# A change to a kernel

A Trainium2 kernel in raw Bass. Each change is traced through the code before it is run; then its result is given, and at the end why.

## The inputs

From the reference program:

~~~python
kernel_name = 'mk_vit_tower_d2_tok_img768_r4_ec25e6'
~~~

The reference program's inputs, by name, type and shape:

~~~text
x: float32 [16, 3, 96, 96]
L0_tok_ln1_g: float32 [768]
L0_tok_ln1_b: float32 [768]
L0_tok_W: float32 [768, 192]
L0_tok_b: float32 [192]
L0_tok_ln2_g: float32 [192]
L0_tok_ln2_b: float32 [192]
L0_tok_cls_token: float32 [192]
L0_tok_pos_embed: float32 [1, 37, 192]
L0_attn_log_slope: float32 [12]
L0_attn_Wq: float32 [192, 192]
L0_attn_Wk: float32 [192, 192]
L0_attn_Wv: float32 [192, 192]
L0_attn_Wo: float32 [192, 192]
L0_attn_Wg1: float32 [192, 16]
L0_attn_Wg2: float32 [16, 192]
L0_attn_ln_w: float32 [192]
L0_attn_ln_b: float32 [192]
L0_ffn_norm1_w: float32 [192]
L0_ffn_w_qkv: float32 [192, 1152]
L0_ffn_w_out: float32 [768, 192]
L0_ffn_norm2_w: float32 [192]
L0_ffn_w_router: float32 [192, 16]
L0_ffn_w_gate_up: float32 [16, 192, 768]
L0_ffn_w_down: float32 [16, 384, 192]
L1_attn_w_qkv: float32 [576, 192]
L1_attn_g_qkv: float32 [192]
L1_attn_w_proj: float32 [192, 192]
L1_attn_g_proj: float32 [192]
L1_ffn_gate_weight: float32 [8, 192]
L1_ffn_gate_bias: float32 [8]
L1_ffn_w1: float32 [8, 128, 192]
L1_ffn_w2: float32 [8, 192, 128]
L1_ffn_w3: float32 [8, 128, 192]
L1_ffn_sw1: float32 [128, 192]
L1_ffn_sw2: float32 [192, 128]
L1_ffn_sw3: float32 [128, 192]
~~~

## The kernel

This version passes the check below. Parts that the changes do not touch are left out, as marked.

~~~python
from contextlib import ExitStack
import numpy as np
import concourse.bass as bass
from concourse import mybir
ALU = mybir.AluOpType
ACT = mybir.ActivationFunctionType
AX = mybir.AxisListType
F32 = mybir.dt.float32
BF16 = mybir.dt.bfloat16
U32 = mybir.dt.uint32
IMAGES = 16
PATCHES = 36
SEQ = PATCHES + 1
PER_TILE = 3
ROWS = PER_TILE * SEQ
TILES = -(-IMAGES // PER_TILE)
GROUP = 3
GROUPS = TILES // GROUP
COLS = GROUP * ROWS
# ... lines 20 to 26 left out
HEADS = 12
HD1 = E // HEADS
HD2 = 64
KV = 3
REP = HEADS // KV
# ... lines 32 to 35 left out
RING = 4
# ... lines 37 to 43 left out
CONST_PARTS = (("ident", 128), ("swap", 128), ("causal", ROWS), ("block", ROWS), ("ahead", ROWS),
# ... lines 45 to 72 left out
def vit_tower(nc, consts, patches, w_patch, ln1_gb, rows_e, pos_rows, cls_rows, slopes, wqk1, wv1, wo1, wg1, wg2,
              norm_cols, wqk2, wv2, wout2, wrouter0, w_gate_up, w_down, w_tern, g_tern, w_gate1, gate_bias,
              w13, w2, out):
    with ExitStack() as ctx:
        S = Semaphores(nc, ctx)
        def sb(name, shape, dt=F32):
            return ctx.enter_context(nc.sbuf_tensor(name, shape, dt))
# ... lines 80 to 104 left out
        ident = const("ident")
        ident_bf = sb("ident_bf", [128, 128], BF16)
        causal_bf = sb("causal_bf", [ROWS, ROWS], BF16)
# ... lines 108 to 153 left out
        PB = 3
        area_e = sb("area_e", [128, 2 * PB * HEADS * ROWS])
        p_buf = part(area_e, 0, ROWS, "s p n", s=PB, p=HEADS, n=ROWS)
        pt_buf = part(area_e, PB * HEADS * ROWS, ROWS, "s p n", s=PB, p=HEADS, n=ROWS)
# ... lines 158 to 173 left out
        qk2 = part(area_c, 0, 128, "m n", m=8, n=TILES * ROWS)
# ... lines 175 to 177 left out
        o2_t = patch_t
# ... lines 179 to 232 left out
        psum = [ctx.enter_context(nc.psum_tensor(f"slot{n}", [128, 2, 512], F32)) for n in range(RING)]
        def by_tile(slot, width=E, rows=ROWS):
            return slot[:].rearrange("p b (s x) -> p (b s) x", s=2)[0:rows, 0:GROUP, 0:width]
        def tile_cols(t):
            return slice(t * ROWS, (t + 1) * ROWS)
# ... lines 238 to 243 left out
        def on_tiles(ap, n=GROUP):
            return ap.unsqueeze(1).to_broadcast([ap.shape[0], n, ap.shape[1]])
        def along(ap, n):
            return ap.unsqueeze(2).to_broadcast([ap.shape[0], ap.shape[1], n])
        slot_of = {}
        ring = {"uses": 0, "freed": [[] for _ in range(RING)]}
        def take(pe, key, *freed_by):
            n = ring["uses"] % RING
            for s, value in ring["freed"][n]:
                pe.wait_ge(S[s], value)
            ring["freed"][n] = list(freed_by)
            ring["uses"] += 1
            slot_of[key] = psum[n]
            return psum[n]
# ... lines 258 to 269 left out
        def _(pe):
            mm, tr = nc.tensor.matmul, nc.tensor.transpose
            def rows_to_columns(src, g, key, ready, *freed_by):
                slot = take(pe, key, *freed_by)
                for i, t in enumerate(group_tiles(g)):
                    at = slice(i * ROWS, (i + 1) * ROWS)
                    tr(slot[:, 0, at], src[:, t, 0:128], ident[0:ROWS, 0:ROWS])
                    for half in range(2):
                        last = mm(slot[64 * half:64 * half + 64, 1, at], src[:, t, 128:E], ident[0:ROWS, 0:ROWS],
                                  start=True, stop=True)
                last.then_inc(S[ready], 1)
            def project_rows(lhs, w, g, key, ready, *freed_by):
                slot = take(pe, key, *freed_by)
                for i, t in enumerate(group_tiles(g)):
                    dst = by_tile(slot, w.shape[2])[:, i, :]
                    for c, rows in enumerate((128, E - 128)):
                        last = mm(dst, lhs[0:rows, c, tile_cols(t)], w[0:rows, c, :], start=(c == 0), stop=(c == 1))
                last.then_inc(S[ready], 1)
            def project_ints_rows(w, g, key, ready, *freed_by):
                slot = take(pe, key, *freed_by)
                for i, t in enumerate(group_tiles(g)):
                    for c in range(2):
                        last = mm(by_tile(slot, w.shape[2])[:, i, :], q_int_t[:, c, tile_cols(t)], w[:, c, :],
                                  start=(c == 0), stop=(c == 1))
                last.then_inc(S[ready], 1)
            def packed_pairs(pairs, columns):
                for outs, w in pairs:
                    for b in range(2):
                        mm(outs[b], w[:, b, :], columns[:, 0, :], start=True, stop=False, skip_group_check=True)
                for outs, w in pairs:
                    for b in range(2):
                        half = slice(64 * b, 64 * b + 64)
                        last = mm(outs[b], w[half, 2, :], columns[half, 1, :], start=False, stop=True,
                                  skip_group_check=True)
                return last
            pe.wait_ge(S["ident_loaded"], 16)
            for g in range(GROUPS):
                pe.wait_ge(S["patch_normed"], g + 1)
                for u in range(PCH // 2):
                    freed = ([("patch_t_dve", u + 1), ("patch_t_act", u + 1)] if g == 0
                             else [("patch_t_act", PCH // 2 + 2 * (u + 1))])
                    slot = take(pe, ("patch_t", g, u), *freed)
                    for b in range(2):
                        c = 2 * u + b
                        for i, t in enumerate(group_tiles(g)):
                            last = tr(slot[:, b, i * ROWS:(i + 1) * ROWS], patch_x[:, t, c * 128:(c + 1) * 128],
                                      ident[0:ROWS, 0:ROWS])
# ... lines 317 to 320 left out
                slot = take(pe, ("embed", g), ("embed_biased", g + 1))
                for i, t in enumerate(group_tiles(g)):
                    for c in range(PCH):
                        last = mm(by_tile(slot)[:, i, :], patch_t[:, c, tile_cols(t)], wp_sb[:, c, :],
# ... lines 325 to 328 left out
            for g in range(GROUPS):
# ... lines 330 to 333 left out
                for m in range(3):
                    slot = take(pe, ("qk1", g, m), ("qk1_silu", 3 * g + m + 1))
# ... lines 336 to 338 left out
                slot = take(pe, ("g1", g), ("g1_copied", g + 1))
                for c, rows in enumerate((128, 64)):
                    last = mm(slot[0:KH, 0, 0:COLS], wg1_sb[0:rows, c, :], x_t[0:rows, c, gcols(g)], start=(c == 0),
# ... lines 342 to 344 left out
                for u, parts in enumerate(((0, 1), (2,))):
                    slot = take(pe, ("gate1", g, u), ("gate1_tanh", 2 * g + u + 1))
                    for b, m in enumerate(parts):
                        last = mm(slot[:, b, 0:COLS], wg2_sb[:, m, :], g1_t[:, gcols(g)], start=True, stop=True)
                    last.then_inc(S["gate1_done"], 1)
            def energies(t):
                for jp in range(2):
                    slot = take(pe, ("energy", t, jp), ("energy_decayed", 2 * t + jp + 1))
                    for m in range(3):
                        for b in range(2):
                            r = 32 * (2 * jp + b)
                            last = mm(slot[0:ROWS, b, m * ROWS:(m + 1) * ROWS], qk1[r:r + 32, 1, m, tile_cols(t)],
                                      qk1[r:r + 32, 0, m, tile_cols(t)], start=True, stop=True)
                    last.then_inc(S["energy_done"], 1)
            def decay_values(t):
                slot = take(pe, ("decay_out", t), ("o1_gated", t + 1))
                pe.wait_ge(S["energy_decayed"], 2 * t + 2)
                for m in range(3):
                    for j in range(4):
                        at = t * E + (4 * m + j) * HD1
                        last = mm(slot[32 * j:32 * j + 32, 0, m * ROWS:(m + 1) * ROWS], v1_wide[:, at:at + 32],
                                  p_buf[:, t % PB, j * 3 + m, :], start=True, stop=True)
# ... lines 367 to 370 left out
            def keep_warm(times, bank=None):
                if bank is None:
                    n = ring["uses"] % RING
                    for s, value in ring["freed"][n]:
                        pe.wait_ge(S[s], value)
                    bank = psum[n][:, 0, :]
                for _ in range(times):
                    mm(bank, ident_bf[:], ident_bf[:].unsqueeze(1).to_broadcast([128, 4, 128]), start=True, stop=True)
            def project_out1(g):
                pe.wait_ge(S["o1_gated"], 3 * g + 3)
                slot = take(pe, ("attn1", g), ("attn1_normed", g + 1))
                for i, t in enumerate(group_tiles(g)):
                    for m in range(3):
                        last = mm(by_tile(slot)[:, i, :], o1_c[:, m, tile_cols(t)], wo1_sb[:, m, :],
                                  start=(m == 0), stop=(m == 2))
                last.then_inc(S["attn1_done"], 1)
            for t in range(TILES):
# ... lines 388 to 390 left out
                if t == GROUP + 2:
                    keep_warm(8, slot_of[("decay_out", t - 2)][:, 1, :])
                energies(t)
                if t:
                    decay_values(t - 1)
            keep_warm(20, slot_of[("decay_out", TILES - 2)][:, 1, :])
            decay_values(TILES - 1)
            pe.wait_ge(S["w_attn2_loaded"], 64)
            def project_qk2(g, u):
                n = 4 * g + u
                slot = take(pe, ("qk2", g, u), ("qk2_raw", n + 1))
                packed_pairs([((slot[:, 0, 0:COLS], slot[:, 1, 0:COLS]), wqk2_sb[:, u])],
                             x_t[:, :, gcols(g)]).then_inc(S["qk2_done"], 1)
            def swap_qk2(g, u):
                n = 4 * g + u
                pe.wait_ge(S["qk2_raw"], n + 1)
                slot = take(pe, ("swap", g, u), ("qk2_sin", n + 1))
                for b in range(2):
                    last = mm(slot[:, b, 0:COLS], const("swap"), raw[:, n % 2, b, :], start=True, stop=True)
                last.then_inc(S["qk2_swapped"], 1)
            for g in range(GROUPS):
                pe.wait_ge(S["x_normed"], 2 + g + 1)
                rows_to_columns(xn, g, ("x1_t", g), "x_turned", ("x_t_ready", 2 + g + 1))
                if g == 0:
                    project_out1(1)
                pe.wait_ge(S["x_t_ready"], 2 + g + 1)
                for u in range(4):
                    project_qk2(g, u)
                    if u:
                        swap_qk2(g, u - 1)
# ... lines 421 to 447 stand in the diff
                    last.then_inc(S["probs_turned"], 1)
# ... lines 449 to 455 stand in the diff
                        last = mm(slot[64 * half:64 * half + 64, b, 0:heads * ROWS], v2[:, t, kv, :],
                                  pt_buf[:, t % PB, first:first + heads, :], start=True, stop=True)
                last.then_inc(S["attended"], 1)
            def project_out2(g):
                pe.wait_ge(S["o2_t_ready"], 3 * g + 3)
                slot = take(pe, ("attn2", g), ("hh_ready", g + 1))
                for i, t in enumerate(group_tiles(g)):
                    for c in range(6):
                        last = mm(by_tile(slot)[:, i, :], o2_t[:, c, tile_cols(t)], wout2_sb[:, c, :],
                                  start=(c == 0), stop=(c == 5))
                last.then_inc(S["attn2_done"], 1)
# ... lines 467 to 483 stand in the diff
                rows_to_columns(hh, g, ("m_t", g), "x_turned", ("m_t_ready", g + 1))
# ... lines 485 to 492 stand in the diff
            project_out2(1)
            router_logits(0)
            turn_moe_rows(1)
            keep_warm(4)
            router_logits(1)
            def feed_up(n, w, columns):
                for part in range(2):
                    take(pe, ("ff", n, part), ("ff_silu" if part == 0 else "ff_hidden", n + 1))
                gate, up = slot_of[("ff", n, 0)], slot_of[("ff", n, 1)]
                for g in range(GROUPS):
                    for part, slot in enumerate((gate, up)):
                        mm(slot[:, g, 0:live_cols(g)], w[:, part, :], columns[:, 0, gcols(g, live_cols(g))],
                           start=True, stop=False, skip_group_check=True)
                for g in range(GROUPS):
                    for part, slot in enumerate((gate, up)):
                        half = slice(64 * part, 64 * part + 64)
                        last = mm(slot[:, g, 0:live_cols(g)], w[half, 2, :], columns[half, 1, gcols(g, live_cols(g))],
                                  start=False, stop=True, skip_group_check=True)
                last.then_inc(S["ff_up"], 2)
            def feed_down(n, down, pieces, hidden_after):
                for g in range(GROUPS):
                    slot = take(pe, ("down", n, g), ("ff_added", GROUPS * n + g + 1))
                    pe.wait_ge(S["ff_hidden"], hidden_after)
                    for i, t in enumerate(group_tiles(g)):
                        rows = min(ROWS, TOKENS - t * ROWS)
                        for c in range(pieces):
                            last = mm(by_tile(slot, rows=rows)[:, i, :], hid[:, n % 2, c, t * ROWS:t * ROWS + rows],
                                      down[:, c, :], start=(c == 0), stop=(c == pieces - 1))
                    last.then_inc(S["ff_down"], 1)
            keep_warm(9)
            pe.wait_ge(S["hot_ready"], 1)
            slot = take(pe, "ranks", ("ranks_used", 1))
            mm(slot[0:ROWS, 0, 0:(TILES + 1) * EXPERTS0], before_bf[0:ROWS, 0:ROWS], hot_bf[:], start=True, stop=False)
            for t in range(TILES):
                rows = min(ROWS, TOKENS - t * ROWS)
                last = mm(slot[0:ROWS, 0, (t + 1) * EXPERTS0:(TILES + 1) * EXPERTS0], ones_bf[0:rows, 0:ROWS],
                          on_tiles(hot_bf[0:rows, t, :], TILES - t), start=False, stop=(t == TILES - 1))
            last.then_inc(S["ranks_done"], 1)
            keep_warm(28)
            pe.wait_ge(S["slots_found"], 1)
            slot = take(pe, "slot_ids", ("slots_ready", 1))
            for k in range(2):
                for t in range(TILES):
                    rows = min(ROWS, TOKENS - t * ROWS)
                    n = k * TILES + t
                    last = mm(slot[:, 0, 0:2 * BLOCKS], at_position[0:rows, n, :],
                              block_id[0:rows, n].rearrange("p a n -> p (a n)"), start=(n == 0), stop=(n == 2 * TILES - 1))
            last.then_inc(S["slot_ids_done"], 1)
            def sum_tern():
                pe.wait_ge(S["tern_summed"], 2)
                slot = take(pe, "tern_sum", ("tern_mean_ready", 1))
                mm(slot[:, 0, 0:2], ones[0:KH, :], tern_abs[:], start=True, stop=True).then_inc(S["tern_sum_done"], 1)
            def run_blocks(when):
                blocks = STAGES[when]
                def turn_block(n):
                    pe.wait_ge(S[f"{when}_in{n % XB}"], 16 * (n // XB + 1))
                    slot = take(pe, (when, "turned", n), (f"{when}_columns", n + 1))
                    for c in range(2):
                        last = tr(slot[:, 0, c * BLOCK:(c + 1) * BLOCK], xb[:, n % XB, c * 128:(c + 1) * 128], ident)
                    last.then_inc(S[f"{when}_turned"], 1)
                def block_up(n):
                    pe.wait_ge(S[f"{when}_columns"], n + 1)
                    pe.wait_ge(S[f"expert_loaded{blocks[n] % HELD}"], 32 * (blocks[n] // HELD + 1))
                    slot = take(pe, (when, "up", n), (f"{when}_hidden", n + 1))
                    w = expert_up(blocks[n])
                    for gate_or_up in range(2):
                        for m in range(FF0 // 128):
                            at = gate_or_up * FF0 + m * 128
                            mm(slot[:, gate_or_up, m * BLOCK:(m + 1) * BLOCK], w[:, at:at + 128], xb_t[:, n % 2, 0, :],
                               start=(m == 0), stop=False, skip_group_check=True)
                    for m in range(FF0 // 128):
                        at = FULL + m * 128
                        for gate_or_up in range(2):
                            half = slice(64 * gate_or_up, 64 * gate_or_up + 64)
                            last = mm(slot[:, gate_or_up, m * BLOCK:(m + 1) * BLOCK], w[half, at:at + 128],
                                      xb_t[half, n % 2, 1, :], start=False, stop=True, skip_group_check=True)
                    last.then_inc(S[f"{when}_up"], 2)
                def block_down(n):
                    pe.wait_ge(S[f"{when}_hidden"], n + 1)
                    slot = take(pe, (when, "down", n), (f"{when}_out", n + 1))
                    for c in range(3):
                        last = mm(slot[:, 0, 0:E], hid_t[:, n % 2, c, :], expert_down(blocks[n])[:, c, :],
# ... lines 575 to 587 left out
                ring["freed"] = [[] for _ in range(RING)]
            keep_warm(16)
# ... lines 590 to 594 left out
            def turn_ints(g, n):
                pe.wait_ge(S["quantised"], n + 1)
                slot = take(pe, ("ints_t", n), ("ints_t_ready", n + 1))
                view = slot[:].bitcast(BF16)
                for c in range(2):
                    for i, t in enumerate(group_tiles(g)):
                        last = tr(view[0:KH, c, i * 112:i * 112 + ROWS], q_int[:, t, c * KH:(c + 1) * KH],
                                  ident_bf[0:ROWS, 0:ROWS])
                last.then_inc(S["ints_turned"], 1)
            def project_ints(g):
                turn_ints(g, g)
                slot = take(pe, ("dq", g), ("dq_ready", g + 1))
                for i, t in enumerate(group_tiles(g)):
                    pe.wait_ge(S["diag_ready"], t + 1)
                    last = mm(slot[:, 0, i * ROWS:(i + 1) * ROWS], ones[0:ROWS, :], diag[:, t % 2, :],
# ... lines 610 to 613 left out
                for m in range(3):
                    slot = take(pe, ("qk3", g, m), ("k3_scaled", 3 * g + m + 1), ("q3_copied", 3 * g + m + 1))
                    for b in range(2):
                        for c in range(2):
                            at = b * 384 + m * 128
                            last = mm(slot[:, b, 0:COLS], tern[:, c, at:at + 128], q_int_t[:, c, gcols(g)],
# ... lines 620 to 622 left out
            def masked_scores3(t):
                n = TILES + t
                for jp in range(2):
                    slot = take(pe, ("score3", t, jp), ("below_max", 2 * t + jp + 1))
                    for b in range(2):
                        mm(slot[0:ROWS, b, 0:COLS], ident_bf[0:ROWS, 0:ROWS], on_tiles(block_bf[:], 3),
                           start=True, stop=False, skip_group_check=True)
                    for m in range(3):
                        for b in range(2):
                            r = 32 * (2 * jp + b)
                            last = mm(slot[0:ROWS, b, m * ROWS:(m + 1) * ROWS], qk3[r:r + 32, 0, m, tile_cols(t)],
                                      qk3[r:r + 32, 1, m, tile_cols(t)], start=False, stop=True, skip_group_check=True)
                    last.then_inc(S["score_done"], 1)
            def attend3(t):
                n = TILES + t
                pe.wait_ge(S["probs_t_dve"], n + 1)
                pe.wait_ge(S["probs_t_act"], n + 1)
                slot = take(pe, ("attend3", t), ("o3_columns", t + 1))
                for m in range(3):
                    for j in range(4):
                        p = 3 * j + m
                        at = (t * HEADS + 4 * m + j) * (HD1 + 1)
                        last = mm(slot[32 * j:32 * j + 32, 0, m * ROWS:(m + 1) * ROWS], v3_wide[:, at:at + 32],
                                  pt_buf[:, n % PB, p, :], start=True, stop=True)
                last.then_inc(S["attended"], 1)
            def turn_back3(t):
                pe.wait_ge(S["o3_columns"], t + 1)
                slot = take(pe, ("o3_rows", t), ("o3_scaled", t + 1))
                for m in range(3):
                    last = tr(slot[0:ROWS, 0, m * 128:(m + 1) * 128], o3_c[:, t % 2, m * ROWS:(m + 1) * ROWS], ident)
                last.then_inc(S["o3_turned"], 1)
            keep_warm(75)
            project_ints(0)
            keep_warm(8)
            for t in range(TILES):
# ... lines 658 to 663 left out
                if t >= 1:
                    turn_probs(TILES, t - 1)
# ... lines 666 to 672 left out
            turn_probs(TILES, TILES - 1)
# ... lines 674 to 678 left out
            keep_warm(18)
            turn_ints(0, 2)
            project_out3(0)
            keep_warm(12)
            turn_ints(1, 3)
            project_out3(1)
            keep_warm(5)
            pe.wait_ge(S["w_ff1_loaded"], 64)
            order = [EXPERTS1] + list(range(EXPERTS1))
# ... lines 688 to 690 left out
            for g in range(GROUPS):
                if g:
                    keep_warm(6)
                pe.wait_ge(S["x_normed"], 6 + g + 1)
                rows_to_columns(xn, g, ("x4_t", g), "x_turned", ("x_t_ready", 4 + g + 1))
                if not shared:
                    shared = [take(pe, ("ff", 0, part), ("ff_silu" if part == 0 else "ff_hidden", 1)) for part in range(2)]
# ... lines 698 to 708 left out
        def _(sp):
            def load(dst, src, sem):
                sp.dma_start(dst, src).then_inc(S[sem], 16)
            for t in group_tiles(0):
                load(patch_all[:, t, :], patches[t], "patch_loaded0")
            load(ident, consts[:, 0:128], "ident_loaded")
# ... lines 715 to 788 left out
        def _(pool):
# ... lines 790 to 811 left out
            nc.gpsimd.tensor_copy(causal_bf[:], const("causal", ROWS))
            nc.gpsimd.tensor_copy(block_bf[:], const("block", ROWS))
            nc.gpsimd.tensor_copy(before_bf[:], const("before"))
            nc.gpsimd.tensor_copy(ident_bf[:], ident).then_inc(S["masks_made"], 1)
# ... lines 816 to 818 left out
            for g in range(GROUPS):
                pool.wait_ge(S["h0_ready"], g + 1)
                nc.gpsimd.tensor_tensor(h[1][:, gt(g), :], h[0][:, gt(g), :], on_tiles(re_sb[:, 4, :]),
# ... lines 822 to 839 left out
            def scaled_probs(t, u):
                pool.wait_ge(S["sums_inverted"], 2 * t + u + 1)
                heads = slice(8 * u, 8 + 4 * u)
                p = p_buf[:, t % PB, heads, :]
                nc.gpsimd.tensor_tensor(p, p, along(rsum[:, t:t + 1, heads].rearrange("p t h -> p (t h)"), ROWS),
                                        ALU.mult).then_inc(S["probs_scaled"], 1)
# ... lines 846 to 884 left out
        def _(act):
            fn = nc.scalar.activation
            act.wait_ge(S["ln1_loaded"], 16)
            for g in range(GROUPS):
                for u in range(PCH // 2):
                    act.wait_ge(S["patch_turned"], 3 * g + u + 1)
                    for b in ((1,) if g == 0 else (0, 1)):
                        c = 2 * u + b
                        fn(patch_t[:, c, gcols(g)], slot_of[("patch_t", g, u)][:, b, 0:COLS], ACT.Identity,
# ... lines 894 to 896 left out
            for hd in range(HEADS):
                last = fn(decay[:, hd % 4, hd // 4, :], const("ahead", ROWS), ACT.Exp, scale=slope_sb[:, hd:hd + 1])
            last.then_inc(S["decay_exp"], 1)
            def columns(key, turned, n, g, dst, ready):
                act.wait_ge(S[turned], n)
                fn(dst[:, :, gcols(g)], slot_of[key][:, :, 0:COLS], ACT.Copy).then_inc(S[ready], 1)
            for g in range(GROUPS):
                columns(("x0_t", g), "x_turned", g + 1, g, x_t, "x_t_ready")
                for m in range(3):
                    act.wait_ge(S["qk1_done"], 3 * g + m + 1)
                    fn(qk1[:, :, m, gcols(g)], slot_of[("qk1", g, m)][:, :, 0:COLS], ACT.Silu).then_inc(S["qk1_silu"], 1)
                act.wait_ge(S["v1_done"], g + 1)
                fn(v1[:, gt(g), :], by_tile(slot_of[("v1", g)]), ACT.Silu).then_inc(S["v1_silu"], 1)
                act.wait_ge(S["g1_done"], g + 1)
                fn(g1_t[:, gcols(g)], slot_of[("g1", g)][0:KH, 0, 0:COLS], ACT.Copy).then_inc(S["g1_copied"], 1)
                for u, parts in enumerate((slice(0, 2), slice(2, 3))):
                    act.wait_ge(S["gate1_done"], 2 * g + u + 1)
                    fn(gate1[:, parts, gcols(g)], slot_of[("gate1", g, u)][:, 0:2 - u, 0:COLS], ACT.Tanh,
                       scale=0.5).then_inc(S["gate1_tanh"], 1)
            act.wait_ge(S["norm_cols_loaded"], 16)
            for g in range(GROUPS):
                act.wait_ge(S["x_turned"], 2 + g + 1)
                for c in range(2):
                    last = fn(x_t[:, c, gcols(g)], slot_of[("x1_t", g)][:, c, 0:COLS], ACT.Copy,
                              scale=ncol_sb[:, c, 0:1])
                last.then_inc(S["x_t_ready"], 1)
                for u in range(4):
                    n = 4 * g + u
                    act.wait_ge(S["qk2_done"], n + 1)
                    if n >= 2:
                        act.wait_ge(S["qk2_swapped"], n - 1)
                        act.wait_ge(S["qk2_cos"], n - 1)
                    fn(raw[:, n % 2], slot_of[("qk2", g, u)][:, :, 0:COLS], ACT.Copy).then_inc(S["qk2_raw"], 1)
                act.wait_ge(S["v2_done"], g + 1)
                src = by_tile(slot_of[("v2", g)])
                for i, t in enumerate(group_tiles(g)):
                    last = fn(v2[:, t, :, :], src[:, i, :].rearrange("p (k d) -> p k d", k=KV), ACT.Copy)
                last.then_inc(S["v2_copied"], 1)
            def exps(n, unit, heads, src):
                act.wait_ge(S["nmax_ready"], 2 * n + unit + 1)
                if n >= PB:
                    act.wait_ge(S["probs_turned"], 2 * (n - PB + 1))
                for i in range(heads):
                    at = 8 * unit + i
                    last = fn(p_buf[:, (TILES + n) % PB, at, :], src(i), ACT.Exp, bias=nmax[:, n, at:at + 1],
                              accum_out=rsum[:, n, at:at + 1])
                last.then_inc(S["probs"], 1)
            def turned_probs(n):
# ... lines 945 to 963 stand in the diff
                    columns2(t - 2)
            turned_probs(TILES - 1)
            columns2(TILES - 2)
            columns2(TILES - 1)
            for g in range(GROUPS):
                act.wait_ge(S["x_turned"], 4 + g + 1)
                for c in range(2):
                    last = fn(m_t[:, c, gcols(g)], slot_of[("m_t", g)][:, c, 0:COLS], ACT.Copy,
                              scale=ncol_sb[:, c, 1:2])
                last.then_inc(S["m_t_ready"], 1)
            act.wait_ge(S["top0_ready"], 1)
            fn(pair_w[:, 1, :], rt[0][:, :, 1], ACT.Exp).then_inc(S["router_exp"], 1)
            def run_blocks(when):
                blocks = STAGES[when]
                def block_columns(n):
                    act.wait_ge(S[f"{when}_turned"], n + 1)
                    if n >= 2:
                        act.wait_ge(S[f"{when}_up"], 2 * (n - 1))
                    for c in range(2):
                        last = fn(xb_t[:, n % 2, c, :], slot_of[(when, "turned", n)][:, 0, c * BLOCK:(c + 1) * BLOCK],
                                  ACT.Copy, scale=ncol_sb[:, c, 1:2])
                    last.then_inc(S[f"{when}_columns"], 1)
                block_columns(0)
                for n in range(len(blocks)):
                    if n + 1 < len(blocks):
                        block_columns(n + 1)
                    act.wait_ge(S[f"{when}_up"], 2 * n + 1)
                    if n >= 2:
                        act.wait_ge(S[f"{when}_hidden"], n - 1)
                    fn(sb_silu[:, n % 2, :], slot_of[(when, "up", n)][:, 0, 0:3 * BLOCK],
# ... lines 994 to 999 left out
            def silu(n):
# ... lines 1001 to 1003 left out
                for g in range(GROUPS):
                    last = fn(silu_buf[:, n % 2, gcols(g, live_cols(g))], slot_of[("ff", n, 0)][:, g, 0:live_cols(g)],
                              ACT.Silu)
                last.then_inc(S["ff_silu"], 1)
            def int_columns(n, g):
                act.wait_ge(S["ints_turned"], n + 1)
                view = slot_of[("ints_t", n)][:].bitcast(BF16)
                for c in range(2):
                    last = fn(q_int_t[:, c, gcols(g)].rearrange("p (i x) -> p i x", x=ROWS),
                              view[0:KH, c, 0:3 * 112].rearrange("p (i x) -> p i x", x=112)[:, :, 0:ROWS], ACT.Copy)
                last.then_inc(S["ints_t_ready"], 1)
            def scales_and_queries(g):
                int_columns(g, g)
                act.wait_ge(S["dq_done"], 3 * g + 3)
                fn(dq[:, gcols(g)], slot_of[("dq", g)][:, 0, 0:COLS], ACT.Copy).then_inc(S["dq_ready"], 1)
                for m in range(3):
                    act.wait_ge(S["qk3_done"], 3 * g + m + 1)
                    fn(qk3[:, 0, m, gcols(g)], slot_of[("qk3", g, m)][:, 0, 0:COLS], ACT.Copy).then_inc(S["q3_copied"], 1)
            def columns3(t):
# ... lines 1023 to 1025 left out
                fn(o3_c[:, t % 2, :], slot_of[("attend3", t)][:, 0, 0:COLS], ACT.Copy).then_inc(S["o3_columns"], 1)
            for g in range(GROUPS):
                scales_and_queries(g)
            for t in range(TILES):
                n = TILES + t
                for jp in range(2):
                    act.wait_ge(S["below_max"], 2 * t + jp + 1)
                    p = p_buf[:, (TILES + n) % PB, 6 * jp:6 * jp + 6, :]
                    fn(p, p, ACT.Exp, scale=q_scale[:, t:t + 1]).then_inc(S["probs"], 1)
# ... lines 1035 to 1046 left out
            for g in range(GROUPS):
                act.wait_ge(S["logits1_done"], g + 1)
                fn(lg[:, gt(g), 0:EXPERTS1], by_tile(slot_of[("logits1", g)], EXPERTS1),
# ... lines 1050 to 1057 left out
        def _(dve):
# ... lines 1059 to 1064 left out
            def statistics(norm, g, src, square=False, pieces=1, rms=None, plain=True, begun=0):
                width = src.shape[2] // pieces
                for i, t in enumerate(group_tiles(g)):
                    if i < begun:
                        continue
                    for p in range(pieces):
                        last = v.bn_stats(stats[:, t, p, :], src[:, i, p * width:(p + 1) * width])
# ... lines 1072 to 1085 left out
            def normalise(norm, g, dst, src, centre=True, rms=None):
                scale = norm if rms is None else rms
                dve.wait_ge(S["norm_rstd"], nth(scale, g))
                for i, t in enumerate(group_tiles(g)):
                    r = rstd[:, scale, t:t + 1]
                    if centre:
                        last = v.tensor_scalar(dst[:, i, :], src[:, i, :], mv[:, norm, t, 0:1], r, ALU.subtract, ALU.mult)
                    else:
                        last = v.tensor_scalar(dst[:, i, :], src[:, i, :], r, None, ALU.mult)
# ... lines 1095 to 1111 left out
            for g in range(GROUPS):
                dve.wait_ge(S["embed_done"], g + 1)
                v.tensor_tensor(y0[:, gt(g), :], by_tile(slot_of[("embed", g)]), on_tiles(re_sb[:, 0, :]),
# ... lines 1115 to 1119 left out
                after(v.tensor_tensor(z0[:, gt(g), :], z0[:, gt(g), :], on_tiles(gm_rows[:]), ALU.mult))
                v.tensor_tensor(h[0][:, gt(g), :], z0[:, gt(g), :], on_tiles(add_rows[:]),
# ... lines 1122 to 1128 left out
            v.tensor_tensor(flat, flat, on_tiles(keep, HEADS), ALU.mult).then_inc(S["decay_ready"], 1)
            dve.wait_ge(S["decay_ready"], 1)
            def gated(t):
                dve.wait_ge(S["decay_out_done"], t + 1)
                dve.wait_ge(S["gate1_tanh"], 2 * (t // GROUP) + 2)
                v.scalar_tensor_tensor(o1_c[:, :, tile_cols(t)], gate1[:, :, tile_cols(t)], 1.0,
                                       slot_of[("decay_out", t)][:, 0, 0:COLS].rearrange("p (m n) -> p m n", m=3),
                                       ALU.add, ALU.mult).then_inc(S["o1_gated"], 1)
            def decayed(t):
                for jp in range(2):
                    dve.wait_ge(S["energy_done"], 2 * t + jp + 1)
                    if t >= PB:
                        dve.wait_ge(S["decay_out_done"], t - PB + 1)
                    v.tensor_tensor(p_buf[:, t % PB, 6 * jp:6 * jp + 6, :].rearrange("p (b m) n -> p b (m n)", b=2),
# ... lines 1143 to 1148 left out
            def h1_and_statistics(g):
# ... lines 1150 to 1152 left out
                after(v.tensor_tensor(z0[:, gt(g), :], z0[:, gt(g), :], on_tiles(re_sb[:, 3, :]), ALU.mult))
# ... lines 1154 to 1174 left out
            def rotated(g, u):
                n = 4 * g + u
                dve.wait_ge(S["qk2_swapped"], n + 1)
                for b in range(2):
                    last = v.tensor_tensor(rsin[:, n % 2, b, :].rearrange("p (i s) -> p i s", s=SEQ),
                                           slot_of[("swap", g, u)][:, b, 0:COLS].rearrange("p (i s) -> p i s", s=SEQ),
                                           sin[:, u // 3, :].unsqueeze(1).to_broadcast([128, COLS // SEQ, SEQ]),
                                           ALU.mult)
                last.then_inc(S["qk2_sin"], 1)
                dve.wait_ge(S["qk2_sin"], n + 1)
                dve.wait_ge(S["qk2_cos"], n + 1)
                v.tensor_tensor(qk2[:, 2 * u:2 * u + 2, gcols(g)], rsin[:, n % 2], rcos[:, n % 2],
                                ALU.add).then_inc(S["qk2_rotated"], 1)
            decay_norm_statistics(1)
            h1_and_statistics(1)
            rotated(0, 0)
            rotated(0, 1)
            gqa_rows(1)
            rotated(0, 2)
            rotated(0, 3)
            x2_rows(1)
            for u in range(4):
                rotated(1, u)
            def negative_max(n, unit, src, per):
                dve.wait_ge(S["score_done"], 2 * n + unit + 1)
                at = (8 if n < TILES else 6) * unit
                dst = nmax[:, n % TILES, at:at + 2 * per].rearrange("p (b i) -> p b i", b=2)
                return v.tensor_reduce(dst, src, AX.X, ALU.max, negate=True)
            def turned_probs(n):
                dve.wait_ge(S["probs_turned"], 2 * n + 1)
# ... lines 1205 to 1218 stand in the diff
                inverted_sums(t, 0)
                inverted_sums(t, 1)
            turned_probs(TILES - 1)
            def moe_rows(g):
                normalise(RMS_MOE, g, xr[:, gt(g), 0:E], hh[:, gt(g), :], centre=False).then_inc(S["x_normed"], 1)
            for g in range(GROUPS):
                dve.wait_ge(S["attn2_done"], g + 1)
                v.tensor_tensor(hh[:, gt(g), :], by_tile(slot_of[("attn2", g)]), x2[:, gt(g), :],
                                ALU.add).then_inc(S["hh_ready"], 1)
                dve.wait_ge(S["hh_ready"], g + 1)
                statistics(RMS_MOE, g, hh[:, gt(g), :], square=True)
                if g == 0:
                    moe_rows(0)
            for g in range(GROUPS):
                dve.wait_ge(S["logits0_done"], g + 1)
                v.tensor_copy(lg[:, gt(g), :], by_tile(slot_of[("logits0", g)], EXPERTS0)).then_inc(S["logits0_copied"], 1)
                dve.wait_ge(S["logits0_copied"], g + 1)
                for t in group_tiles(g):
                    last = v.max(top[:, t, :], lg[:, t, :])
                after(last)
                for t in group_tiles(g):
                    last = v.max_index(top_i[:, t, :], top[:, t, :], lg[:, t, :])
                after(last)
                if g == 0:
                    moe_rows(1)
            after(v.tensor_copy(top_f[:], top_i[:, :, 0:2]))
            iota = on_tiles(const("iota", ROWS), TILES)
            dve.wait_ge(S["pool_consts"], 1)
            for k in range(2):
                last = v.tensor_tensor(hot[:, k], iota, along(top_f[:, :, k], EXPERTS0), ALU.is_equal)
# ... lines 1249 to 1269 left out
            v.scalar_tensor_tensor(rt[2][:], rank, float(BLOCK), on_tiles(share[:, 3, :], TILES), ALU.is_ge, ALU.mult)
            last = v.tensor_tensor(rt[3][:], rank, on_tiles(const("own_slot", ROWS), TILES), ALU.add)
# ... lines 1272 to 1286 left out
            after(v.tensor_tensor(in_block[:], on_tiles(const("block_at", ROWS), 2 * TILES),
                                  spread(slot_tile[:, 1, :], BLOCKS), ALU.is_equal))
            v.tensor_tensor(at_position[:], on_tiles(const("position", ROWS), 2 * TILES),
# ... lines 1290 to 1311 left out
            def tern_means():
                dve.wait_ge(S["tern_sum_done"], 1)
                for n, count in enumerate((3 * E * E, E * E)):
# ... lines 1315 to 1319 left out
            def tern_rounded():
                for n, cols in enumerate((slice(0, 5 * E), slice(5 * E, 6 * E))):
# ... lines 1322 to 1383 left out
            def add_expert(n, dst, weight):
                for g in range(GROUPS):
                    dve.wait_ge(S["ff_down"], GROUPS * n + g + 1)
                    for i, t in enumerate(group_tiles(g)):
# ... lines 1388 to 1391 left out
            def gained(g, norm, src, gain, centre):
                for i, t in enumerate(group_tiles(g)):
                    if centre:
                        last = v.scalar_tensor_tensor(qa[:, t, :], src[:, i, :], mv[:, norm, t, 0:1], gt_sb[:, gain, :],
                                                      ALU.subtract, ALU.mult)
                    else:
                        last = v.tensor_tensor(qa[:, t, :], src[:, i, :], gt_sb[:, gain, :], ALU.mult)
# ... lines 1399 to 1422 left out
            def quantised_rows(g):
# ... lines 1424 to 1426 left out
                for t in group_tiles(g):
                    if t >= 2:
                        dve.wait_ge(S["dq_done"], t - 1)
                    v.tensor_scalar(diag[:, t % 2, :], ident[0:ROWS, 0:ROWS], amax[:, t, 3:4], None,
                                    ALU.mult).then_inc(S["diag_ready"], 1)
            def keys_and_values3(g):
# ... lines 1433 to 1438 left out
                src = by_tile(slot_of[("v3", g)])
                for i, t in enumerate(group_tiles(g)):
                    last = v.tensor_scalar(v3[:, t, :, 0:HD1], src[:, i, :].rearrange("p (k d) -> p k d", k=HEADS),
                                           amax[:, t, 3:4], None, ALU.mult)
                last.then_inc(S["v3_scaled"], 1)
            def below_max3(t):
                n = TILES + t
                if n >= PB:
                    dve.wait_ge(S["probs_turned"], 2 * (n - PB + 1))
                for jp in range(2):
                    src = slot_of[("score3", t, jp)][0:ROWS, :, 0:COLS].rearrange("p b (i x) -> p b i x", x=ROWS)
                    after(negative_max(n, jp, src, 3))
                    heads = slice(6 * jp, 6 * jp + 6)
                    v.tensor_tensor(p_buf[:, (TILES + n) % PB, heads, :].rearrange("p (b i) x -> p b i x", b=2), src,
                                    nmax[:, t, heads].rearrange("p (b i) -> p b i", b=2).unsqueeze(3).to_broadcast(
                                        [ROWS, 2, 3, ROWS]), ALU.add).then_inc(S["below_max"], 1)
            def scaled3(t):
                dve.wait_ge(S["o3_turned"], t + 1)
                src = slot_of[("o3_rows", t)][0:ROWS, 0, 0:384].rearrange("p (i d) -> p i d", d=32)
                after(v.reciprocal(rsum[:, t, :], src[:, :, HD1]))
                v.tensor_tensor(o3[:, t, :].rearrange("p (i d) -> p i d", d=HD1), src[:, :, 0:HD1],
# ... lines 1460 to 1482 left out
            def h3_rows(g):
                dve.wait_ge(S["attn3_done"], g + 1)
                src = by_tile(slot_of[("attn3", g)])
                for i, t in enumerate(group_tiles(g)):
                    last = v.scalar_tensor_tensor(h[3][:, t, :], src[:, i, :], amax[:, t, 3:4], h[2][:, t, :],
# ... lines 1488 to 1508 left out
            after(v.tensor_tensor(rt[0][:, :, 0:8], score, on_tiles(gb_sb[:], TILES), ALU.add))
# ... lines 1510 to 1512 left out
            def two_largest(values, width, hot):
# ... lines 1514 to 1520 left out
                numbers = on_tiles(const("iota", ROWS)[:, 0:width], TILES)
# ... lines 1522 to 1545 left out
def constants():
    c = np.zeros((128, CONST_WIDTH), np.float32)
    def put(name, value):
        at, width = CONST_AT[name]
        c[:value.shape[0], at:at + width] = value.reshape(value.shape[0], width)
    put("ident", np.eye(128))
# ... lines 1552 to 1554 left out
    same = r[:, None] // SEQ == r[None, :] // SEQ
# ... lines 1556 to 1584 left out
def kernel(**inputs):
# ... lines 1586 to 1647 left out
    for name, value in arrays.items():
        arrays[name] = value = np.ascontiguousarray(value)
        args.append(nc.dram_tensor(name, value.shape, mybir.dt.from_np(value.dtype), kind="ExternalInput").ap())
# ... lines 1651 to 1654 left out
~~~

## The check

Each version is built for the chip and then run in the instruction-level simulator with its race detector on. The run must end, and the outputs must be finite and agree with the reference within bounds. A version can fail by a data race, a semaphore race, a deadlock, NaN or inf, wrong values, a read of memory that it has not written, or a refusal by the build. The simulator fills memory that was never written with NaN and refuses most reads of bytes that still belong to an earlier tile. The race detector takes semaphore waits and drains, with what follows from them, as order. Queue order serves between TensorE's matmuls and transposes, except in the row-tile case below; on another engine it does not order a compute instruction's write after an earlier compute instruction's read, whatever the distance. It also counts as data races, when nothing orders them, two engines on one PSUM bank and 32-partition quadrant, reads included; two matmuls from different row tiles of one tiling mode into one bank and quadrant; and two Pool instructions in which different Q7 cores both read or both write the same 16 partitions, the cores being counted from each operand's start partition. A wait on an engine's compute instruction covers its earlier compute instructions. Most reads of SBUF or PSUM bytes last written under another tensor's name are refused, padding included.

## Change 1, to the kernel above

~~~diff
--- before.py
+++ after.py
@@ -421,27 +421,54 @@
                 project_rows(x_t, wv2_sb, g, ("v2", g), "v2_done", ("v2_copied", g + 1))
                 swap_qk2(g, 3)
             pe.wait_ge(S["masks_made"], 1)
-            def masked_scores2(t):
-                for u, heads in enumerate((REP, 2)):
-                    slot = take(pe, ("score2", t, u), ("probs", 2 * t + u + 1))
-                    for b in range(2):
-                        mm(slot[0:ROWS, b, 0:heads * ROWS], ident_bf[0:ROWS, 0:ROWS],
-                           on_tiles(causal_bf[:], heads), start=True, stop=False, skip_group_check=True)
-                    for i in range(heads):
-                        for b in range(2):
-                            q, k = (i, 6) if u == 0 else (4 + i, 7)
-                            r = 64 * b
-                            last = mm(slot[0:ROWS, b, i * ROWS:(i + 1) * ROWS], qk2[r:r + 64, q, tile_cols(t)],
-                                      qk2[r:r + 64, k, tile_cols(t)], start=False, stop=True, skip_group_check=True)
-                    last.then_inc(S["score_done"], 1)
+            left = [list(freed) for freed in ring["freed"]]
+            def free_before(n):
+                for s, value in left[n]:
+                    pe.wait_ge(S[s], value)
+                left[n] = []
+            def masked_score2(t, bank, i, q, k, half):
+                r = 64 * half
+                return mm(bank[0:ROWS, i * ROWS:(i + 1) * ROWS], qk2[r:r + 64, q, tile_cols(t)], qk2[r:r + 64, k, tile_cols(t)],
+                          start=False, stop=True, skip_group_check=True)
+            def mask2(bank):
+                mm(bank[0:ROWS, 0:REP * ROWS], ident_bf[0:ROWS, 0:ROWS], on_tiles(causal_bf[:], REP), start=True, stop=False,
+                   skip_group_check=True)
+            def first_scores2(t):
+                free_before(0)
+                if t:
+                    pe.wait_ge(S["probs"], 2 * t - 1)
+                for half in range(2):
+                    mask2(psum[0][:, half])
+                for i in range(REP):
+                    for half in range(2):
+                        last = masked_score2(t, psum[0][:, half], i, i, 6, half)
+                last.then_inc(S["score_done"], 1)
+            def last_scores2(t, half):
+                if half == 0:
+                    free_before(1)
+                    if t:
+                        pe.wait_ge(S["probs"], 2 * t)
+                    mask2(psum[1][:, 0])
+                else:
+                    pe.wait_ge(S["half_scored"], t + 1)
+                for i in range(2):
+                    last = masked_score2(t, psum[1][:, 0], 2 * half + i, 4 + i, 7, half)
+                last.then_inc(S["score_done" if half else "half_scored"], 1)
+            def turn_probs2(t, u):
+                free_before(2 - u)
+                pe.wait_ge(S["probs_scaled"], 2 * t + u + 1)
+                if t:
+                    pe.wait_ge(S[("probs_t_dve", "probs_t_act")[u]], t)
+                for i in range((8, 4)[u]):
+                    bank = psum[2][:, i // 4] if u == 0 else psum[1][:, 1]
+                    last = tr(bank[0:ROWS, (i % 4) * ROWS:(i % 4 + 1) * ROWS], p_buf[:, t % PB, 8 * u + i, :],
+                              ident[0:ROWS, 0:ROWS])
+                last.then_inc(S["probs_turned"], 1)
             def turn_probs(base, t):
                 for u, heads in enumerate((8, 4)):
                     n = base + t
                     slot = take(pe, ("probs_t", n, u), ("probs_t_dve" if u == 0 else "probs_t_act", n + 1))
-                    if base == 0:
-                        pe.wait_ge(S["probs_scaled"], 2 * n + u + 1)
-                    else:
-                        pe.wait_ge(S["probs"], 2 * n + 2)
+                    pe.wait_ge(S["probs"], 2 * n + 2)
                     for i in range(heads):
                         last = tr(slot[0:ROWS, i // 4, (i % 4) * ROWS:(i % 4 + 1) * ROWS],
                                   p_buf[:, (TILES + n) % PB, 8 * u + i, :], ident[0:ROWS, 0:ROWS])
@@ -449,7 +476,10 @@
             def attend2(t):
                 pe.wait_ge(S["probs_t_dve"], t + 1)
                 pe.wait_ge(S["probs_t_act"], t + 1)
-                slot = take(pe, ("attend2", t), ("o2_t_ready", t + 1))
+                free_before(3)
+                if t:
+                    pe.wait_ge(S["o2_t_ready"], t)
+                slot = psum[3]
                 for b, at, heads, kvs in ((0, 0, 4, (0, 1)), (1, 8, 2, (2, 2))):
                     for half, kv in enumerate(kvs):
                         first = at + half * heads
@@ -467,17 +497,19 @@
             for t in range(TILES):
                 pe.wait_ge(S["qk2_rotated"], 4 * (t // GROUP) + 4)
                 pe.wait_ge(S["v2_copied"], t // GROUP + 1)
-                if t == 2:
-                    keep_warm(10, slot_of[("probs_t", 0, 1)][:, 1, :])
-                masked_scores2(t)
+                first_scores2(t)
+                last_scores2(t, 0)
+                if t == 0:
+                    free_before(2)
+                    keep_warm(1, psum[2][:, 0])
+                else:
+                    turn_probs2(t - 1, 0)
+                last_scores2(t, 1)
+                if t == 0:
+                    keep_warm(12, psum[2][:, 0])
                 if t >= 1:
-                    if t == 1:
-                        keep_warm(5)
-                    else:
-                        keep_warm(4, slot_of[("probs_t", t - 2, 1)][:, 1, :])
-                    turn_probs(0, t - 1)
+                    turn_probs2(t - 1, 1)
                 if t >= 2:
-                    keep_warm(4, slot_of[("probs_t", t - 1, 1)][:, 1, :])
                     attend2(t - 2)
             def turn_moe_rows(g):
                 pe.wait_ge(S["hh_ready"], g + 1)
@@ -485,8 +517,12 @@
             def router_logits(g):
                 pe.wait_ge(S["m_t_ready"], g + 1)
                 project_rows(m_t, wr0_sb, g, ("logits0", g), "logits0_done", ("logits0_copied", g + 1))
+            ring["uses"] += -ring["uses"] % RING
+            ring["freed"] = [[("probs", 2 * TILES - 1)], [("probs", 2 * TILES), ("probs_t_act", TILES)],
+                             [("probs_t_dve", TILES)], [("o2_t_ready", TILES)]]
             project_out2(0)
-            turn_probs(0, TILES - 1)
+            turn_probs2(TILES - 1, 0)
+            turn_probs2(TILES - 1, 1)
             attend2(TILES - 2)
             attend2(TILES - 1)
             turn_moe_rows(0)
@@ -945,19 +981,18 @@
                 act.wait_ge(S["probs_turned"], 2 * n + 2)
                 if n >= PB:
                     act.wait_ge(S["attended"], n - PB + 1)
-                fn(pt_buf[:, n % PB, 8:12, :], slot_of[("probs_t", n, 1)][0:ROWS, 0, 0:4 * ROWS].rearrange(
-                    "p (i x) -> p i x", x=ROWS), ACT.Copy).then_inc(S["probs_t_act"], 1)
+                bank = psum[1][:, 1] if n < TILES else slot_of[("probs_t", n, 1)][:, 0]
+                fn(pt_buf[:, n % PB, 8:12, :], bank[0:ROWS, 0:4 * ROWS].rearrange("p (i x) -> p i x", x=ROWS), ACT.Copy).then_inc(S["probs_t_act"], 1)
             def columns2(t):
                 act.wait_ge(S["attended"], t + 1)
                 for b, c in enumerate((slice(0, 4), slice(4, 6))):
                     heads = 4 - 2 * b
-                    last = fn(o2_t[:, c, tile_cols(t)], slot_of[("attend2", t)][:, b, 0:heads * ROWS].rearrange(
+                    last = fn(o2_t[:, c, tile_cols(t)], psum[3][:, b, 0:heads * ROWS].rearrange(
                         "p (i n) -> p i n", n=ROWS), ACT.Copy)
                 last.then_inc(S["o2_t_ready"], 1)
             for t in range(TILES):
-                s0, s1 = slot_of[("score2", t, 0)], slot_of[("score2", t, 1)]
-                exps(t, 0, 8, lambda i: s0[0:ROWS, i // 4, (i % 4) * ROWS:(i % 4 + 1) * ROWS])
-                exps(t, 1, 4, lambda i: s1[0:ROWS, i // 2, (i % 2) * ROWS:(i % 2 + 1) * ROWS])
+                exps(t, 0, 8, lambda i: psum[0][0:ROWS, i // 4, (i % 4) * ROWS:(i % 4 + 1) * ROWS])
+                exps(t, 1, 4, lambda i: psum[1][0:ROWS, 0, i * ROWS:(i + 1) * ROWS])
                 if t >= 1:
                     turned_probs(t - 1)
                 if t >= 2:
@@ -1205,14 +1240,16 @@
                 if n >= PB:
                     dve.wait_ge(S["attended"], n - PB + 1)
                 v.tensor_copy(pt_buf[:, n % PB, 0:8, :].rearrange("p (b i) x -> p b (i x)", b=2),
-                              slot_of[("probs_t", n, 0)][0:ROWS, :, 0:4 * ROWS]).then_inc(S["probs_t_dve"], 1)
+                              (psum[2] if n < TILES else slot_of[("probs_t", n, 0)])[0:ROWS, :, 0:4 * ROWS]).then_inc(
+                                  S["probs_t_dve"], 1)
             def inverted_sums(t, u):
                 dve.wait_ge(S["probs"], 2 * t + u + 1)
                 heads = slice(8 * u, 8 + 4 * u)
                 v.reciprocal(rsum[:, t, heads], rsum[:, t, heads]).then_inc(S["sums_inverted"], 1)
             for t in range(TILES):
                 for u, per in enumerate((4, 2)):
-                    src = slot_of[("score2", t, u)][0:ROWS, :, 0:per * ROWS].rearrange("p b (i x) -> p b i x", x=ROWS)
+                    src = (psum[0][0:ROWS, :, 0:4 * ROWS].rearrange("p b (i x) -> p b i x", x=ROWS) if u == 0 else
+                           psum[1][0:ROWS, 0, 0:4 * ROWS].rearrange("p (b i x) -> p b i x", b=2, x=ROWS))
                     negative_max(t, u, src, per).then_inc(S["nmax_ready"], 1)
                 if t >= 1:
                     turned_probs(t - 1)
~~~

### Trace

1. Hunks in order.
- PE scores: `masked_scores2` becomes `first_scores2` (psum[0], both banks) and `last_scores2` (psum[1] bank 0, both halves, new semaphore `half_scored`). `turn_probs2` writes psum[2] and psum[1] bank 1. `left` and `free_before` carry the old ring waits. `turn_probs` loses its `base == 0` branch.
- `attend2`: fixed psum[3], waits `o2_t_ready >= t`.
- PE tile loop: new order, with `keep_warm` into psum[2] bank 0 at t=0.
- After the loop: `uses` is rounded up to a multiple of 4, `ring["freed"]` is overwritten, then `project_out2(0)` and two `turn_probs2(5, u)` calls.
- ACT: `turned_probs`, `columns2` and `exps` read fixed slots.
- DVE: `turned_probs` and `negative_max` read fixed slots.

2. Constants. SEQ=37, ROWS=111, TILES=ceil(16/3)=6, GROUPS=2, REP=4, PB=3, RING=4. REP*ROWS=444 fp32 fits a 512-column bank. `p_buf[:, t % PB]` equals the old `(TILES+n) % PB` because 6 is a multiple of 3.

3. New name `half_scored`. The `Semaphores` class is left out, so whether it creates names on demand cannot be read. It gets one increment per tile from PE, and half 1 of tile t waits for t+1. Only tile t's half 0 can supply that value, so there is no ambiguity.

4. Row tiles in psum[1] bank 0. Half 0 reads qk2 partitions 0-63 and half 1 reads partitions 64-127, both writing one bank. The Trainium skill, PSUM — Partial Sum Buffer, states that different row tiles may not access one bank at once and that software must synchronise them.
- `pe.wait_ge(S["half_scored"], t + 1)` orders half 1 after half 0.
- Tile t's half 0 waits `probs >= 2t`, which follows exps(t-1,1), `nmax_ready` and `score_done` from half 1 of t-1.
- In `first_scores2` each half has its own bank.

Both directions are ordered.

5. Written bits. `mask2` has `start=True` over columns 0..443. The score matmuls add with `start=False` at `2*half+i` = 0,1,2,3. Head order matches the old layout (b*2+i), which is what ACT's `i * ROWS` and DVE's `(b i x)` view with b=2, i=2 expect. The transposes of `turn_probs2(t-1,1)` go to bank 1 and leave bank 0's bits alone. Values stay as before.

6. Bank sharing in the loop.
- psum[0] at tile t waits `probs >= 2t-1`, which is exps(t-1,0). That followed DVE's max through `nmax_ready`. At t=0, `free_before(0)` covers the earlier user.
- psum[2] at `turn_probs2(t,0)` waits `probs_t_dve >= t`, the copy of t-1.
- The `keep_warm` calls at t=0 come after `free_before(2)` and have no reader.
- psum[1] bank 1 waits `probs_t_act >= t`. Bank 0 readers are in a different bank.
- psum[3] waits `o2_t_ready >= t`.

Each rewrite names its last reader.

7. Can the loop itself stall? PE at t=1: `first_scores2(1)` needs probs 1 and `last_scores2(1,0)` needs probs 2. Both follow from score_done 1 and 2, issued at t=0. `turn_probs2(0,0)` needs probs_scaled 1, which needs sums_inverted 1. DVE's loop issues `negative_max(t,0)`, `negative_max(t,1)`, `turned_probs(t-1)`, then `inverted_sums(t,0)` and `inverted_sums(t,1)`. At t=0 the sums follow score_done 2, so they arrive.

At t=3, `turn_probs2(2,0)` needs probs_scaled 5, which needs sums_inverted 5, from DVE trip 2. That trip needs probs_turned 3 (PE trip 2) and probs 5 (ACT trip 2). It also needs `probs_t_dve >= 2`, from DVE trip 2. All of these come from earlier trips.

`turn_probs2(2,1)` needs `probs_t_act >= 2`, from ACT trip 2, which waits probs_turned 4 from PE trip 2. `attend2(1)` needs probs_t_dve 2, probs_t_act 2 and o2_t_ready 1, from `columns2(0)` in ACT trip 2, after attended 1 from PE trip 2.

At t=5 the pattern is the same: `attend2(3)` waits o2_t_ready 3, from ACT trip 4. ACT's `exps(5,…)` waits probs_turned 6, from PE trip 3. The loop completes with probs 12, probs_turned 10 and attended 4. The Pool caller of `scaled_probs` is left out.

8. Tail, `project_out2(0)`. It waits `o2_t_ready >= 3`, already met. `take` sees uses % 4 = 0, so it takes psum[0] and waits `probs >= 11`, which is exps(5,0). That completes. It sets freed[0] to `hh_ready` 1, which DVE raises after `turned_probs(5)`.

9. Tail, attention.
- `turn_probs2(5,0)` needs probs_scaled 11, which needs sums_inverted 11, and probs_t_dve 5; sums_inverted 11 and probs_t_dve 5 are both from DVE trip 5.
- `turn_probs2(5,1)` needs probs_scaled 12 and probs_t_act 5, from ACT trip 5, which waits probs_turned 10 and attended 2.
- `attend2(4)` needs o2_t_ready 4, from `columns2(3)` in ACT trip 5.
- `attend2(5)` needs probs_t_dve 6, probs_t_act 6 and o2_t_ready 5. ACT's tail runs `turned_probs(5)`, then `columns2(4)` after attended 5, so o2_t_ready 5 arrives.

No cycle exists here.

10. Ring resumes. The order is `turn_moe_rows(0)`, `project_out2(1)`, `router_logits(0)`, `turn_moe_rows(1)`, `keep_warm(4)`, `router_logits(1)`. This assumes nothing unprinted lies between them, and the diff context shows no such line.
- ("m_t",0) takes psum[1] and waits probs 12 and probs_t_act 6, the last readers of both banks.
- ("attn2",1) takes psum[2] after probs_t_dve 6 and o2_t_ready 6.
- logits0(0) takes psum[3] after o2_t_ready 6, and waits m_t_ready 1. ACT raises that after `columns2(5)` and x_turned 5.
- ("m_t",1) takes psum[0] after hh_ready 1, and its own wait is hh_ready 2 from attn2_done 2.
- `keep_warm(4)` uses psum[1] after m_t_ready 1.

Every value is reachable.

11. Is any `left` entry lost when `ring["freed"]` is overwritten? Entries 0, 1 and 2 are consumed at t=0, and entry 3 at `attend2(0)` in trip 2. psum[3] is untouched before then. All four are spent before the overwrite.

12. Does the shifted ring phase matter later? Later users go through `slot_of`, and `take` waits on freed entries whatever the phase. The reset `ring["freed"] = [[] …]` sits in left-out lines, whose barrier cannot be read. With the printed code, each slot's predecessor stays the take four uses back.

13. SBUF side.
- PE reads `p_buf` after probs_scaled, as before.
- `exps` overwrites `p_buf` after `probs_turned >= 2(n-2)`, and increments still come two per tile in the order u=0, u=1, so 2n+1 and 2n+2 keep their meaning.
- `score_done` also stays at two per tile, with unit 0 first.
- The removed `keep_warm` calls carried only ring waits for their own dummy writes.
- Third-attention calls use n≥6 and the `slot_of` branch.

The counts hold.

14. Semaphore ambiguity. Each counter waited on in the new code has one incrementing engine in program order. `probs` comes from ACT, `probs_t_dve` from DVE and `o2_t_ready` from ACT. No new wait can be met by two sources.

15. Weighing. No fault was found on any schedule. The riskiest new access is the pair of row-tile matmuls into psum[1] bank 0, closed by `pe.wait_ge(S["half_scored"], t + 1)` and `pe.wait_ge(S["probs"], 2 * t)`. The remaining doubt lies in the unseen creation of `half_scored`. The version is expected to pass.

Verdict before the run: it passes the check (chance of passing: 82 in 100).

### Result

The version passed the check. It also gave the right result on a Trainium2 chip.

## Why change 1 passed

A near version failed with a data race:

~~~text
PsumBankConflict: PSUM bank conflict (core 0): PE WRITE(slot1) and the earlier PE WRITE(slot1) both use PSUM bank 2, partitions 0-31, and nothing orders them: the earlier instruction is PE instruction #417 and engine PE is only synchronized with PE instructions through #402. PSUM collision: two Tensor Engine matmuls from different row tiles (stationary operands at SBUF partitions 0 and 64, tiling mode 64x128) write the same PSUM bank quadrant (partitions 0-110 and 0-110) without ordering. The PE array runs different row tiles of one tiling mode concurrently; on trn2 this is NRT error 1004 (PSUM_COLLISION) at 4 or more fp32 columns per matmul and silently wrong sums at 1-2 columns.
[cut]
~~~

From that version to this one:

~~~diff
--- before.py
+++ after.py
@@ -450,8 +450,9 @@
                         pe.wait_ge(S["probs"], 2 * t)
                     mask2(psum[1][:, 0])
+                else:
+                    pe.wait_ge(S["half_scored"], t + 1)
                 for i in range(2):
                     last = masked_score2(t, psum[1][:, 0], 2 * half + i, 4 + i, 7, half)
-                if half:
-                    last.then_inc(S["score_done"], 1)
+                last.then_inc(S["score_done" if half else "half_scored"], 1)
             def turn_probs2(t, u):
                 free_before(2 - u)
~~~

The change moves both halves of the last four heads into one PSUM bank, `psum[1][:, 0]`. In `masked_score2`, `r = 64 * half` starts the `qk2` operands at partition 0 or 64, which are two row tiles, and both write partitions 0-110. The old `masked_scores2` was protected by `slot[0:ROWS, b, ...]`: each row tile had its own bank, as `first_scores2` still does.

The deciding rule is in the Trainium skill, PSUM — Partial Sum Buffer: different row tiles may not use one bank at once, and software must synchronise them. The message agrees. Queue order does not count here.

The near version had no wait between the halves that covers half 0's matmuls. Its message names slot1, PSUM bank 2, operands at partitions 0 and 64 and partitions 0-110. With two banks a slot, bank 2 is likely `psum[1][:, 0]`. The pair is likely the last half-0 matmul (#417) and the first half-1 matmul.

The passing version increments `half_scored` on the last half-0 matmul, and half 1 starts behind `pe.wait_ge(S["half_scored"], t + 1)`. The reverse order, half 1 of tile t-1 before half 0 of tile t, is held by `pe.wait_ge(S["probs"], 2 * t)`, which follows `nmax_ready` and `score_done`.

The trace in hindsight. Step 4 decided it: it named the two row tiles in `psum[1][:, 0]` and the `half_scored` wait, the line the near version lacked. One detail of step 12 was false: the reset `ring["freed"] = [[] for _ in range(RING)]` is printed; only lines 575 to 587 before it are left out. The verdict did not depend on it. The counts recomputed as written: after the loop `probs` 12, `probs_turned` 10, `attended` 4.

Some steps rested on left-out lines, among them step 3 (creation of `half_scored`), step 7 (the Pool caller of `scaled_probs`) and step 12 (whatever barrier stands before the later reset of `ring["freed"]`). The pass settles these doubts: the name builds, the loop ends, and the ring's new phase raised no race.

To carry over. When a change packs matmuls into fewer PSUM banks, compare the start partitions and tiling modes of their operands: two row tiles of one tiling mode writing one bank and quadrant need a wait that covers the earlier matmul or an explicit drain, both within a trip and from one trip to the next.
